# A change to a kernel

A Trainium2 kernel in Tile for eight cores. Each change is traced through the code before it is run; then its result is given, and at the end why.

## The inputs

From the reference program:

~~~python
kernel_name = 'mk_xattn_ffn_d2_seqx_r4_b75a77'
~~~

The reference program's inputs, by name, type and shape, before any split over the cores:

~~~text
x: bfloat16 [16, 256, 256]
ctx_1024: bfloat16 [16, 256, 256]
L0_ffn_gate_w: bfloat16 [256, 8]
L0_ffn_gate_b: bfloat16 [8]
L0_ffn_w1: bfloat16 [8, 256, 1024]
L0_ffn_b1: bfloat16 [8, 1024]
L0_ffn_w2: bfloat16 [8, 1024, 256]
L0_ffn_b2: bfloat16 [8, 256]
L1_xattn_w_q: bfloat16 [256, 256]
L1_xattn_w_kv: bfloat16 [512, 256]
L1_xattn_w_out: bfloat16 [256, 256]
L1_xattn_b_out: bfloat16 [256]
L1_ffn_w1: bfloat16 [1024, 256]
L1_ffn_b1: bfloat16 [1024]
L1_ffn_w2: bfloat16 [256, 1024]
L1_ffn_b2: bfloat16 [256]
~~~

## The kernel

This version passes the check below.

~~~python
import ml_dtypes
import numpy as np
from concourse import mybir
F32 = mybir.dt.float32
BF16 = mybir.dt.bfloat16
U32 = mybir.dt.uint32
F16 = mybir.dt.float16
ACTF = mybir.ActivationFunctionType
OP = mybir.AluOpType
AX = mybir.AxisListType
H, DK, D, E, FF, HID = 16, 16, 256, 8, 1024, 1024
EPS = 1e-5
def input_shard_spec():
    every = ("core_a", "core_b", "hbm")
    return {"x": (every, None, None), "ctx_1024": (every, None, None)}
def kernel(tc, ins, outs):
    nc = tc.nc
    V, S, G, T = nc.vector, nc.scalar, nc.gpsimd, nc.tensor
    out = outs[0]
    from contextlib import ExitStack
    with ExitStack() as stack, ExitStack() as stack2:
        cpool = stack.enter_context(tc.tile_pool(name="consts", bufs=1))
        wk = stack.enter_context(tc.tile_pool(name="work", bufs=2))
        ps = stack.enter_context(tc.psum_pool(name="psum", bufs=1))
        def const(shape, dt, name):
            return cpool.tile(shape, dt, name=name)
        xf = ins["x"][:, :, :].flatten_outer_dims()
        cf = ins["ctx_1024"][:, :, :].flatten_outer_dims()
        xsb = const([128, 4, D], BF16, "xsb")
        csb = const([128, 4, D], BF16, "csb")
        ctxT = const([128, 2, 512], BF16, "ctxT")
        wqT = const([128, 2, D], BF16, "wqT")
        wkvT = const([128, 2, 2 * D], BF16, "wkvT")
        woT = const([128, 2, D], BF16, "woT")
        w1fT = const([128, 2, HID], BF16, "w1fT")
        w2fT = const([128, 8, D], BF16, "w2fT")
        b1T = const([128, 1, 64], BF16, "b1T")
        par = (np.arange(128) // 16) % 2
        cst = np.concatenate([np.stack([1.0 - par, par], 1), np.tile(np.arange(8.0), (128, 1)),
                              np.full((128, 4), -0.5)], 1).astype(np.float32)
        cst_t = nc.inline_tensor(cst, name="c_misc")
        ident_t = nc.inline_tensor(np.eye(128).astype(ml_dtypes.bfloat16), name="c_ident")
        heads = np.arange(128) // 16
        same_t = nc.inline_tensor(np.concatenate([heads[:, None] == np.arange(8)[None], heads[:, None] == heads[None]],
                                                 1).astype(ml_dtypes.bfloat16), name="c_heads")
        same = const([128, 136], BF16, "same")
        cm = const([128, 14], F32, "cm")
        pmask, iota8, mhalf = cm[:, 0:2], cm[:, 2:10], cm[:, 10:14]
        identb = const([128, 128], BF16, "identb")
        gw = const([128, 2, E], BF16, "gw")
        gb = const([128, E], BF16, "gb")
        b2e = const([E, D], BF16, "b2e")
        bo = const([128, D], BF16, "bo")
        b2f = const([128, D], BF16, "b2f")
        b1f = const([128, HID], BF16, "b1f")
        w1_sb = [const([128, 2, FF], BF16, f"w1_{e}") for e in range(E)]
        w2_sb = [const([128, 8, D], BF16, f"w2_{e}") for e in range(E)]
        v0 = const([128, 4, H, 17], BF16, "v0")
        v1 = const([128, 4, H, 17], BF16, "v1")
        zero = const([128, 512], BF16, "zero")
        junk = const([128, 1], F32, "junk")
        low = const([128, 1], F32, "low")
        high = const([128, 1], F32, "high")
        ones = const([128, 128], BF16, "ones")
        ones8 = const([128, 128], BF16, "ones8")
        def load_expert(e):
            nc.sync.dma_start(out=w1_sb[e][:], in_=ins["L0_ffn_w1"][e, :, :].rearrange("(c p) f -> p c f", p=128))
            nc.sync.dma_start(out=w2_sb[e][:], in_=ins["L0_ffn_w2"][e, :, :].rearrange("(c p) d -> p c d", p=128))
        def load_rows(q, dst, src, hb):
            q.dma_start(out=dst[:, 2 * hb:2 * hb + 2, :],
                        in_=src[hb * 256:(hb + 1) * 256, :].rearrange("(b p) d -> p b d", p=128))
        G.memset(b1f[:], 0.0)
        load_rows(nc.sync, xsb, xf, 0)
        nc.sync.dma_start_transpose(out=ctxT[:], in_=cf)
        nc.scalar.dma_start(out=cm[:], in_=cst_t[:])
        nc.scalar.dma_start(out=identb[:], in_=ident_t[:])
        load_rows(nc.scalar, csb, cf, 0)
        load_rows(nc.scalar, xsb, xf, 1)
        load_rows(nc.scalar, csb, cf, 1)
        nc.sync.dma_start_transpose(out=wkvT[:], in_=ins["L1_xattn_w_kv"][:, :])
        nc.sync.dma_start_transpose(out=wqT[:], in_=ins["L1_xattn_w_q"][:, :])
        nc.sync.dma_start(out=gw[:], in_=ins["L0_ffn_gate_w"][:, :].rearrange("(c p) e -> p c e", p=128))
        nc.sync.dma_start(out=gb[:], in_=ins["L0_ffn_gate_b"][:].partition_broadcast(128))
        nc.sync.dma_start_transpose(out=b1T[:], in_=ins["L0_ffn_b1"][:, :].rearrange("e (c p) -> (e c) p", p=128))
        load_expert(0)
        load_expert(1)
        nc.sync.dma_start(out=same[:], in_=same_t[:])
        nc.sync.dma_start(out=b2e[:], in_=ins["L0_ffn_b2"][:, :])
        nc.sync.dma_start(out=bo[:], in_=ins["L1_xattn_b_out"][:].partition_broadcast(128))
        nc.sync.dma_start(out=b2f[:], in_=ins["L1_ffn_b2"][:].partition_broadcast(128))
        nc.sync.dma_start(out=b1f[0:1, :], in_=ins["L1_ffn_b1"][:].unsqueeze(0))
        for e in range(2, E):
            load_expert(e)
        nc.sync.dma_start_transpose(out=woT[:], in_=ins["L1_xattn_w_out"][:, :])
        nc.sync.dma_start_transpose(out=w1fT[:], in_=ins["L1_ffn_w1"][:, :])
        nc.sync.dma_start_transpose(out=w2fT[:], in_=ins["L1_ffn_w2"][:, :])
        x1 = const([128, 4, D], F32, "x1")
        acc = const([128, 4, D], F32, "acc")
        x3 = x1
        send = [const([128, D], BF16, f"send{i}") for i in range(4)]
        k1T = const([128, 2, 512], BF16, "k1T")
        w2q = const([128, 8, D], F16, "w2q")
        bqh = const([128, D], F16, "bqh")
        b1c = const([128, 64], F32, "b1c")
        def mm(shape, dt=F32):
            return ps.tile(shape, dt, name="mm", tag="mm", bufs=2)
        def ln_stats(src, nb, mv, i):
            if i == 0:
                mv.append(wk.tile([128, nb, 6], F32, name="st", tag="st"))
                mv.append(wk.tile([128, nb, 2], F32, name="mv", tag="mv"))
            V.bn_stats(out=mv[0][:, i, :], in_=src[:, i, :])
            V.bn_aggr(out=mv[1][:, i, :], in_=mv[0][:, i, :])
        def layernorm(src, nb, dst, scale=1.0, mv=None):
            if mv is None:
                mv = []
                for i in range(nb):
                    ln_stats(src, nb, mv, i)
            mv = mv[1]
            rs = wk.tile([128, nb], F32, name="rs", tag="rs")
            G.tensor_scalar(out=rs[:], in0=mv[:, :, 1], scalar1=EPS, scalar2=scale ** -2, op0=OP.add, op1=OP.mult)
            G.tensor_tensor(out=rs[:], in0=rs[:], in1=mhalf[:, :nb], op=OP.pow)
            for i in range(nb):
                V.tensor_scalar(out=dst[:, i, :], in0=src[:, i, :], scalar1=mv[:, i, 0:1], scalar2=rs[:, i:i + 1],
                                op0=OP.subtract, op1=OP.mult)
        def transposes(src, nb):
            t = mm([128, 1024], BF16)
            for c in range(2):
                for i in range(nb):
                    o = (c * nb + i) * 128
                    T.transpose(t[:, o:o + 128], src[:, i, c * 128:(c + 1) * 128], identb[:])
            return t[:, :2 * nb * 128].rearrange("p (c n) -> p c n", c=2)
        def masked(psrc, qm):
            for c in range(2):
                for k in range(2):
                    V.tensor_scalar(out=qm[c][:, k, :], in0=psrc[:, c, :], scalar1=pmask[:, k:k + 1],
                                    scalar2=None, op0=OP.mult)
        def warm(func):
            S.activation(out=junk[:], in_=pmask[:, 0:1], func=func)
        def qtiles(nq):
            return [wk.tile([128, 2, nq], BF16, name=f"qm{c}", tag=f"qm{c}", bufs=3) for c in range(2)]
        def quant43(src, dst, shape, how):
            u = wk.tile(shape, F32, name="fq_u", tag="fqu", bufs=3)
            s = wk.tile(shape, F32, name="fq_s", tag="fqs", bufs=3)
            if how == "w":
                V.scalar_tensor_tensor(out=u[:], in0=src, scalar=-1.0, in1=src, op0=OP.mult, op1=OP.max)
                V.tensor_scalar(out=u[:], in0=u[:], scalar1=2.0 ** -6, scalar2=2.0 ** 28, op0=OP.max, op1=OP.mult)
                V.scalar_tensor_tensor(out=s[:], in0=src, scalar=2.0 ** 8, in1=u[:], op0=OP.mult, op1=OP.add)
            else:
                if "a" in how:
                    S.activation(out=u[:], in_=src, func=ACTF.Relu, scale=2.0 ** 20, bias=low[:])
                    S.activation(out=u[:], in_=u[:], func=ACTF.Identity, bias=high[:])
                else:
                    V.tensor_scalar(out=u[:], in0=src, scalar1=2.0 ** 2, scalar2=2.0 ** 20, op0=OP.max, op1=OP.mult)
                V.scalar_tensor_tensor(out=s[:], in0=src, scalar=0.0, in1=u[:], op0=OP.max, op1=OP.add)
            (G if "p" in how else V).tensor_tensor(out=dst, in0=s[:], in1=u[:], op=OP.subtract)
        def attention(qm, kT, vaug, b0, nb, avs, busy=0):
            nq = nb * 128
            kc, vb = (b0 // 2) * 256, (b0 // 2) * 2
            units = [(c, rp, kb) for c in range(2) for rp in range(2) for kb in range(2)]
            exs = {}
            def qk(u):
                c, rp, kb = units[u]
                sc = ps.tile([128, 2, 512], F32, name="sc", tag="sc", bufs=2)
                for j in range(2):
                    r = (2 * rp + j) * 32
                    T.matmul(sc[:, j, :2 * nq], lhsT=kT[r:r + 32, c, kc + kb * 128:kc + kb * 128 + 128],
                             rhs=qm[c][r:r + 32, :, :], start=True, stop=True)
                ex = wk.tile([128, 2, 512], BF16, name="ex", tag="ex", bufs=3)
                S.activation(out=ex[:, :, :2 * nq], in_=sc[:, :, :2 * nq], func=ACTF.Exp, scale=0.25)
                exs[u] = ex
            def av(u):
                c, rp, kb = units[u]
                ex = exs.pop(u)
                if u == 0:
                    for i in range(nb):
                        avs.append(ps.tile([128, 512], F32, name=f"av{i}", tag="av", bufs=2)[:, :])
                for j in range(2):
                    for par in range(2):
                        h = c * 8 + (2 * rp + j) * 2 + par
                        for i in range(nb):
                            T.matmul(avs[i][:, h * 17:(h + 1) * 17],
                                     lhsT=ex[:, j, par * nq + i * 128:par * nq + (i + 1) * 128],
                                     rhs=vaug[:, vb + kb, h, :], start=(u == 0 and j == 0 and par == 0),
                                     stop=(u == 7 and j == 1 and par == 1), skip_group_check=True)
                for _ in range(busy):
                    T.matmul(avs[0][:, 272:512], lhsT=zero[:, 0:128], rhs=zero[:, 0:240], start=False, stop=False,
                             skip_group_check=True)
            return [(lambda u=u: qk(u), lambda u=u: av(u)) for u in range(8)]
        def safe_attention(qm, kT, vaug, b0, nb, avs, busy=0):
            kc, vb = (b0 // 2) * 256, (b0 // 2) * 2
            def head(h):
                c, r = h // 8, (h % 8) // 2 * 32
                if h == 0:
                    for i in range(nb):
                        avs.append(ps.tile([128, 512], F32, name=f"sav{i}", tag="av", bufs=2)[:, :])
                for i in range(nb):
                    sc = mm([128, 256])
                    T.matmul(sc[:], lhsT=qm[c][r:r + 32, h % 2, i * 128:(i + 1) * 128], rhs=kT[r:r + 32, c, kc:kc + 256],
                             start=True, stop=True)
                    nm = wk.tile([128, 1], F32, name="nm", tag="nm")
                    V.reduce_max(out=nm[:], in_=sc[:], axis=AX.X)
                    V.tensor_scalar(out=nm[:], in0=nm[:], scalar1=-0.25, scalar2=None, op0=OP.mult)
                    pr = wk.tile([128, 256], BF16, name="pr", tag="pr")
                    S.activation(out=pr[:], in_=sc[:], func=ACTF.Exp, scale=0.25, bias=nm[:])
                    t = ps.tile([128, 2, 128], BF16, name="spt", tag="sc", bufs=2)
                    for kb in range(2):
                        T.transpose(t[:, kb, :], pr[:, kb * 128:(kb + 1) * 128], identb[:])
                    pT = wk.tile([128, 2, 128], BF16, name="pT", tag="pT")
                    V.tensor_copy(out=pT[:], in_=t[:])
                    for kb in range(2):
                        T.matmul(avs[i][:, h * 17:(h + 1) * 17], lhsT=pT[:, kb, :], rhs=vaug[:, vb + kb, h, :],
                                 start=(h == 0 and kb == 0), stop=(h == H - 1 and kb == 1), skip_group_check=True)
            return [lambda h=h: head(h) for h in range(H)]
        def normalize(avs, dsts):
            rcs = []
            for av in avs:
                a = av[:, :H * 17].rearrange("p (h d) -> p h d", d=17)
                rcs.append(wk.tile([128, H, 1], F32, name="rc", tag="rc"))
                V.reciprocal(out=rcs[-1][:], in_=a[:, :, 16:17])
            for av, rc, dst in zip(avs, rcs, dsts):
                a = av[:, :H * 17].rearrange("p (h d) -> p h d", d=17)
                V.tensor_tensor(out=dst, in0=a[:, :, 0:16], in1=rc[:].to_broadcast([128, H, 16]), op=OP.mult)
        def attn0(g, attention=attention):
            b0, nb = 2 * g, 2
            xn = wk.tile([128, nb, D], BF16, name="xn", tag="xn")
            layernorm(xsb[:, b0:b0 + nb, :], nb, xn)
            qm = qtiles(nb * 128)
            avs = []
            def begin():
                masked(transposes(xn, nb), qm)
            def end():
                nrm = [wk.tile([128, H, 16], F32, name="nrm", tag="nrm") for _ in range(nb)]
                normalize(avs, [n[:] for n in nrm])
                for i in range(nb):
                    V.tensor_tensor(out=x1[:, b0 + i, :], in0=nrm[i][:].rearrange("p h d -> p (h d)"),
                                    in1=xsb[:, b0 + i, :], op=OP.add)
            return [begin], attention(qm, ctxT, v0, b0, nb, avs, 2 * g), [end]
        def prep_kv():
            def kstep(oc):
                p = ps.tile([128, 2, 512], F32, name="kp", tag="sc", bufs=2)[:, 0, :]
                for c in range(2):
                    T.matmul(p, lhsT=wkvT[:, c, oc * 128:(oc + 1) * 128], rhs=ctxT[:, c, :],
                             start=(c == 0), stop=(c == 1))
                S.activation(out=k1T[:, oc, :], in_=p, func=ACTF.Copy)
            def vstep(b):
                p = mm([128, D])
                for c in range(2):
                    T.matmul(p[:], lhsT=ctxT[:, c, b * 128:(b + 1) * 128], rhs=wkvT[:, c, D:],
                             start=(c == 0), stop=(c == 1))
                V.tensor_copy(out=v1[:, b, :, 0:16], in_=p[:].rearrange("p (h d) -> p h d", h=H))
            return [lambda: kstep(0), lambda: kstep(1)] + [lambda b=b: vstep(b) for b in range(4)]
        def prep_ffn():
            def wstep(k):
                quant43(w2fT[:, 2 * k:2 * k + 2, :], w2q[:, 2 * k:2 * k + 2, :], [128, 2, 256], "w")
            return [lambda k=k: wstep(k) for k in range(4)]
        def route(b0, nb):
            st = {}
            nq = nb * 128
            w = wk.tile([128, nb, E], F32, name="wr", tag="wr")
            xT = wk.tile([128, 2, nq], BF16, name="xT", tag="xT")
            def ln():
                xnf = wk.tile([128, nb, D], F32, name="xnf", tag="xnf", bufs=1)
                layernorm(x1[:, b0:b0 + nb, :], nb, xnf)
                st["hi"] = hi = wk.tile([128, nb, D], BF16, name="hi", tag="xn")
                st["lo"] = lo = wk.tile([128, nb, D], BF16, name="lo", tag="lo", bufs=1)
                V.tensor_copy(out=hi[:], in_=xnf[:])
                V.tensor_tensor(out=lo[:], in0=xnf[:], in1=hi[:], op=OP.subtract)
            def thi():
                V.tensor_copy(out=xT[:], in_=transposes(st["hi"], nb))
            def tlo():
                st["xTl"] = xTl = wk.tile([128, 2, nq], BF16, name="xTl", tag="xTl", bufs=1)
                V.tensor_copy(out=xTl[:], in_=transposes(st["lo"], nb))
            def logits():
                lgp = mm([128, nb, E])
                for i in range(nb):
                    k = 0
                    for src in (xT, st["xTl"]):
                        for c in range(2):
                            T.matmul(lgp[:, i, :], lhsT=src[:, c, i * 128:(i + 1) * 128], rhs=gw[:, c, :],
                                     start=(k == 0), stop=(k == 3))
                            k += 1
                lg = wk.tile([128, nb, E], F32, name="lg", tag="lg")
                V.tensor_tensor(out=lg[:], in0=lgp[:], in1=gb[:].unsqueeze(1).to_broadcast([128, nb, E]), op=OP.add)
                m1 = wk.tile([128, nb, 8], F32, name="m1", tag="m1")
                i1 = wk.tile([128, nb, 8], U32, name="i1", tag="i1")
                fi = wk.tile([128, nb, 2], F32, name="fi", tag="fi")
                oh = wk.tile([128, nb, E], F32, name="oh", tag="oh")
                for i in range(nb):
                    V.max(out=m1[:, i, :], in_=lg[:, i, :])
                    V.max_index(out=i1[:, i, :], in_max=m1[:, i, :], in_values=lg[:, i, :])
                V.tensor_copy(out=fi[:], in_=i1[:, :, 0:2])
                dd = wk.tile([128, nb], F32, name="dd", tag="dd")
                V.tensor_tensor(out=dd[:], in0=m1[:, :, 1], in1=m1[:, :, 0], op=OP.subtract)
                st["dd"], st["fi"], st["oh"] = dd, fi, oh
            def weights():
                dd, fi, oh = st["dd"], st["fi"], st["oh"]
                th = wk.tile([128, nb], F32, name="th", tag="th")
                S.activation(out=th[:], in_=dd[:], func=ACTF.Tanh, scale=0.5)
                w1c = wk.tile([128, nb], F32, name="w1c", tag="w1c")
                w2c = wk.tile([128, nb], F32, name="w2c", tag="w2c")
                V.tensor_scalar(out=w1c[:], in0=th[:], scalar1=-0.5, scalar2=0.5, op0=OP.mult, op1=OP.add)
                V.tensor_scalar(out=w2c[:], in0=th[:], scalar1=0.5, scalar2=0.5, op0=OP.mult, op1=OP.add)
                for i in range(nb):
                    V.tensor_scalar(out=oh[:, i, :], in0=iota8, scalar1=fi[:, i, 0:1], scalar2=w1c[:, i:i + 1],
                                    op0=OP.is_equal, op1=OP.mult)
                    V.tensor_scalar(out=w[:, i, :], in0=iota8, scalar1=fi[:, i, 1:2], scalar2=w2c[:, i:i + 1],
                                    op0=OP.is_equal, op1=OP.mult)
                V.tensor_tensor(out=w[:], in0=w[:], in1=oh[:], op=OP.add)
                st["wb"] = wb = wk.tile([128, nb, E], BF16, name="wb", tag="wb")
                V.tensor_copy(out=wb[:], in_=w[:])
            def bias():
                t = mm([128, 1024], BF16)
                for i in range(nb):
                    T.transpose(t[:E, i * 128:(i + 1) * 128], st["wb"][:, i, :], identb[:])
                st["wT"] = wT = wk.tile([E, nq], BF16, name="wT", tag="wT")
                V.tensor_copy(out=wT[:], in_=t[:E, :nq])
            def bias2():
                p = mm([128, nb, D])
                for i in range(nb):
                    T.matmul(p[:, i, :], lhsT=st["wT"][:, i * 128:(i + 1) * 128], rhs=b2e[:], start=True, stop=True)
                V.tensor_tensor(out=acc[:, b0:b0 + nb, :], in0=p[:], in1=acc[:, b0:b0 + nb, :], op=OP.add)
            return xT, w, [ln, thi, tlo, logits, weights], [bias, bias2]
        def moe(b0, nb, xT, w):
            nq = nb * 128
            hs = {}
            def stage1(e, t):
                if t == 0:
                    hs[e] = wk.tile([128, 8, nq], BF16, name="hT", tag="hT")
                p = ps.tile([128, 4, nq], F32, name="hp", tag="sc", bufs=2)
                for j in range(4):
                    fc = t * 4 + j
                    for c in range(2):
                        T.matmul(p[:, j, :], lhsT=w1_sb[e][:, c, fc * 128:(fc + 1) * 128], rhs=xT[:, c, :],
                                 start=(c == 0), stop=(c == 1))
                for j in range(4):
                    fc = t * 4 + j
                    S.activation(out=hs[e][:, fc, :], in_=p[:, j, :], func=ACTF.Gelu,
                                 bias=b1c[:, e * 8 + fc:e * 8 + fc + 1])
            def stage2(e, i):
                p = mm([128, D])
                for fc in range(8):
                    T.matmul(p[:], lhsT=hs[e][:, fc, i * 128:(i + 1) * 128], rhs=w2_sb[e][:, fc, :],
                             start=(fc == 0), stop=(fc == 7))
                V.scalar_tensor_tensor(out=acc[:, b0 + i, :], in0=p[:], scalar=w[:, i, e:e + 1],
                                       in1=(acc if e else x1)[:, b0 + i, :], op0=OP.mult, op1=OP.add)
            steps = []
            for e in range(E):
                for t in range(2):
                    steps.append(lambda e=e, t=t: stage1(e, t))
                    if e and (e < E - 1 or nb == 1):
                        if t < nb:
                            steps.append(lambda e=e, t=t: stage2(e - 1, t))
                    elif e and t:
                        steps.append(lambda e=e: stage2(e - 1, 0))
            steps.append(lambda: stage2(E - 1, 0))
            for e in (E - 2, E - 1):
                for i in range(1, nb):
                    steps.append(lambda e=e, i=i: stage2(e, i))
            return steps
        def attn1(b0, nb, attention=attention, busy=2):
            nq = nb * 128
            qm = qtiles(nq)
            st = {}
            avs = []
            def stats(i):
                ln_stats(acc[:, b0:b0 + nb, :], nb, st.setdefault("mv", []), i)
            def ln():
                st["xn"] = xn = wk.tile([128, nb, D], BF16, name="xn2", tag="xn2", bufs=2)
                layernorm(acc[:, b0:b0 + nb, :], nb, xn, 1.0, st["mv"])
                for i in range(nb):
                    G.tensor_tensor(out=acc[:, b0 + i, :], in0=acc[:, b0 + i, :], in1=bo[:], op=OP.add)
            def tr():
                st["xT"] = xT = wk.tile([128, 2, nq], BF16, name="x2T", tag="x2T", bufs=2)
                V.tensor_copy(out=xT[:], in_=transposes(st["xn"], nb))
            def q():
                p = mm([128, 2, nq])
                for oc in range(2):
                    for c in range(2):
                        T.matmul(p[:, oc, :], lhsT=wqT[:, c, oc * 128:(oc + 1) * 128], rhs=st["xT"][:, c, :],
                                 start=(c == 0), stop=(c == 1))
                masked(p[:], qm)
            def nrm():
                st["o"] = o = wk.tile([128, nb, D], BF16, name="o", tag="o")
                normalize(avs, [o[:, i, :].rearrange("p (h d) -> p h d", h=H) for i in range(nb)])
            def otr():
                st["oT"] = oT = wk.tile([128, 2, nq], BF16, name="oT", tag="oT", bufs=2)
                V.tensor_copy(out=oT[:], in_=transposes(st["o"], nb))
            def oproj():
                pp = mm([128, nb, D])
                for i in range(nb):
                    for c in range(2):
                        T.matmul(pp[:, i, :], lhsT=st["oT"][:, c, i * 128:(i + 1) * 128], rhs=woT[:, c, :],
                                 start=(c == 0), stop=(c == 1))
                V.tensor_tensor(out=x3[:, b0:b0 + nb, :], in0=pp[:], in1=acc[:, b0:b0 + nb, :], op=OP.add)
            return [lambda i=i: stats(i) for i in range(nb)] + [ln, tr, q], attention(qm, k1T, v1, b0, nb, avs, busy), [nrm, otr, oproj]
        def ffn1(b0, nb, how):
            nq = nb * 128
            st = {}
            def ln():
                st["xn"] = xn = wk.tile([128, nb, D], BF16, name="xn3", tag="xn3", bufs=2)
                layernorm(x3[:, b0:b0 + nb, :], nb, xn, 256.0)
            def tr():
                st["xT"] = xT = wk.tile([128, 2, nq], BF16, name="x3T", tag="x3T", bufs=3)
                if b0:
                    S.activation(out=xT[:], in_=transposes(st["xn"], nb), func=ACTF.Copy)
                else:
                    V.tensor_copy(out=xT[:], in_=transposes(st["xn"], nb))
            def up(i, t):
                if i == 0 and t == 0:
                    st["hq"] = wk.tile([128, 8, nq], F16, name="hq", tag="hq", bufs=2)
                tok = slice(i * 128, (i + 1) * 128)
                p = ps.tile([128, 2, 512], F32, name="up", tag="sc", bufs=2)[:, 0, :] if t == 0 else \
                    ps.tile([128, 512], F32, name="up", tag="av", bufs=2)[:, :]
                p = p.rearrange("p (j q) -> p j q", j=4)
                for j in range(4):
                    fc = 4 * t + j
                    for c in range(2):
                        T.matmul(p[:, j, :], lhsT=w1fT[:, c, fc * 128:(fc + 1) * 128], rhs=st["xT"][:, c, tok],
                                 start=(c == 0), stop=False)
                    T.matmul(p[:, j, :], lhsT=b1f[:, fc * 128:(fc + 1) * 128], rhs=ones8[:], start=False, stop=True)
                quant43(p, st["hq"][:, 4 * t:4 * t + 4, tok], [128, 4, 128], how[2 * i + t])
            def down(i):
                p = mm([128, D])
                for fc in range(8):
                    T.matmul(p[:], lhsT=st["hq"][:, fc, i * 128:(i + 1) * 128], rhs=w2q[:, fc, :],
                             start=(fc == 0), stop=(fc == 7))
                y = wk.tile([128, D], F16, name="y", tag="y")
                V.scalar_tensor_tensor(out=y[:], in0=p[:], scalar=2.0 ** -16, in1=bqh[:], op0=OP.mult, op1=OP.add)
                V.tensor_tensor(out=send[b0 + i][:], in0=y[:], in1=x3[:, b0 + i, :], op=OP.add)
            return [ln, tr], [lambda i=i, t=t: up(i, t) for i in range(nb) for t in range(2)], \
                [lambda i=i: down(i) for i in range(nb)]
        def run(steps):
            for f in steps:
                f()
        def idle(n, tag="mm"):
            p = ps.tile([128, 2, 512], F32, name="idle", tag="sc", bufs=2)[:, 0, :] if tag == "sc" else mm([128, 512])
            for _ in range(n):
                T.matmul(p[:, :256], lhsT=zero[:, 0:128], rhs=zero[:, 0:256], start=True, stop=True)
        def place(main, at, first=0):
            for k, f in enumerate(main):
                if k < first:
                    continue
                for h in at.pop(k, []):
                    h()
                f()
            for k in sorted(at):
                run(at[k])
        def pipe(units, ahead=2):
            steps = [u[0] for u in units[:ahead]]
            for k, u in enumerate(units):
                if k + ahead < len(units):
                    steps.append(units[k + ahead][0])
                steps.append(u[1])
            return steps
        gstat = const([128, 3], BF16, "gstat")
        gvf = const([128, 16], BF16, "gvf")
        gall = const([128, 8, 16], BF16, "gall")
        gint = const([128, 1], mybir.dt.int32, "gint")
        def guard():
            st = {}
            def squares(j):
                st[j] = sq = wk.tile([128, 1024], BF16, name="sq", tag="ex", bufs=3)
                k = (csb, k1T)[j][:].rearrange("p a b -> p (a b)")
                G.tensor_tensor(out=sq[:], in0=k, in1=k, op=OP.mult)
            def norms0():
                n = wk.tile([128, 64], F32, name="gn0", tag="gn0", bufs=1)
                V.reduce_sum(out=n[:], in_=st[0][:].rearrange("p (h d) -> p h d", d=16), axis=AX.X)
                V.reduce_max(out=gstat[:, 1:2], in_=n[:], axis=AX.X)
            def norms1(c):
                if c == 0:
                    st["n"] = wk.tile([8, 2], F32, name="gn", tag="gn", bufs=1)
                p = mm([8, 512])
                T.matmul(p[:], lhsT=same[:, 0:8], rhs=st[1][:, c * 512:(c + 1) * 512], start=True, stop=True)
                V.reduce_max(out=st["n"][:, c:c + 1], in_=p[:], axis=AX.X)
            def gram():
                p = mm([128, 2, 128])
                for oc in range(2):
                    for c in range(2):
                        T.matmul(p[:, oc, :], lhsT=wqT[:, c, oc * 128:(oc + 1) * 128],
                                 rhs=wqT[:, c, oc * 128:(oc + 1) * 128], start=(c == 0), stop=(c == 1))
                st["g"] = gm = wk.tile([128, 2, 128], BF16, name="gm", tag="gm", bufs=1)
                for oc in range(2):
                    V.tensor_tensor(out=gm[:, oc, :], in0=p[:, oc, :], in1=same[:, 8:136], op=OP.mult)
            def gram2():
                p = mm([128, 2, 128])
                for oc in range(2):
                    T.matmul(p[:, oc, :], lhsT=st["g"][:, oc, :], rhs=st["g"][:, oc, :], start=True, stop=True)
                ab = wk.tile([128, 2, 128], F32, name="gab", tag="gab", bufs=1)
                V.tensor_copy(out=ab[:], in_=p[:])
                V.scalar_tensor_tensor(out=ab[:], in0=ab[:], scalar=-1.0, in1=ab[:], op0=OP.mult, op1=OP.max)
                r = wk.tile([128, 2], F32, name="gr", tag="gr", bufs=1)
                V.reduce_sum(out=r[:], in_=ab[:], axis=AX.X)
                V.tensor_tensor(out=gstat[:, 0:1], in0=r[:, 0:1], in1=r[:, 1:2], op=OP.max)
            def rows():
                V.reduce_max(out=gstat[0:8, 2:3], in_=st["n"][:], axis=AX.X)
                p = mm([1, 3, 128])
                for j in range(3):
                    T.matmul(p[:, j, :], lhsT=gstat[:, j:j + 1], rhs=identb[:], start=True, stop=True)
                m = wk.tile([1, 3], F32, name="gm3", tag="gm3", bufs=1)
                V.reduce_max(out=m[:], in_=p[:], axis=AX.X)
                V.tensor_tensor(out=m[:, 0:1], in0=m[:, 0:1], in1=m[:, 2:3], op=OP.mult)
                V.tensor_tensor(out=m[:, 0:1], in0=m[:, 0:1], in1=m[:, 2:3], op=OP.mult)
                V.tensor_scalar(out=m[:, 0:1], in0=m[:, 0:1], scalar1=9e4, scalar2=None, op0=OP.is_le)
                V.tensor_scalar(out=m[:, 1:2], in0=m[:, 1:2], scalar1=300.0, scalar2=m[:, 0:1], op0=OP.is_le,
                                op1=OP.mult)
                st["v"] = v = wk.tile([1, 16], BF16, name="gv", tag="gv", bufs=1)
                V.tensor_scalar(out=v[:], in0=m[:, 1:2].to_broadcast([1, 16]), scalar1=-1.0, scalar2=1.0, op0=OP.mult,
                                op1=OP.add)
            def spread():
                p = mm([128, 16])
                T.matmul(p[:], lhsT=ones[0:1, 0:128], rhs=st["v"][:], start=True, stop=True)
                V.tensor_copy(out=gvf[:], in_=p[:])
                inc = cc.remote_dma_broadcast_einops(gall[:], gvf[:], remote_sem=cc.sems[4], repeat="R p f -> S p R f")
                cc.wait_inc(cc.sems[4], inc, acquire=[gall[:]])
            def flag():
                m = wk.tile([128, 1], F32, name="gf", tag="gf", bufs=1)
                V.reduce_max(out=m[:], in_=gall[:].rearrange("p r f -> p (r f)"), axis=AX.X)
                V.tensor_copy(out=gint[:], in_=m[:])
            return [lambda: squares(0), lambda: squares(1), norms0, gram, gram2, lambda: norms1(0), lambda: norms1(1), rows,
                    spread, flag]
        def redo():
            for g in range(2):
                a, m, e = attn0(g, safe_attention)
                run(a + m + e)
                xT, w, ra, rb = route(2 * g, 2)
                run(ra + moe(2 * g, 2, xT, w) + rb)
                a, m, e = attn1(2 * g, 2, safe_attention)
                run(a + m + e)
                a, u, d = ffn1(2 * g, 2, [""] * 4)
                run(a + u + d)
            with tc.collective(replica_groups=[list(range(8))], shared_outs=[e[:] for e in every], sems=4) as cc:
                for k in range(4):
                    gather(cc, k)
        every = [const([128, 8, D], BF16, f"every{b}") for b in range(4)]
        of = out[:, :, :].flatten_outer_dims().rearrange("(r b p) d -> p r b d", p=128, b=4)
        def gather(cc, b):
            inc = cc.remote_dma_broadcast_einops(every[b][:], send[b][:], remote_sem=cc.sems[b],
                                                 repeat="R p f -> S p R f")
            cc.wait_inc(cc.sems[b], inc, acquire=[every[b][:]])
            for h in range(2):
                q = nc.scalar if b == 3 and h else nc.sync
                q.dma_start(out=of[:, 4 * h:4 * h + 4, b], in_=every[b][:, 4 * h:4 * h + 4])
        def start():
            V.memset(zero[:], 0.0)
            V.memset(ones[:], 1.0)
            G.memset(ones8[:], 256.0)
            G.memset(low[:], -2.0 ** 22)
            G.memset(high[:], 2.0 ** 22)
            G.memset(gstat[:], 0.0)
            G.memset(v0[:, :, :, 16:17], 1.0)
            p = mm([128, 512])
            for _ in range(9):
                T.matmul(p[:], lhsT=zero[:, 0:128], rhs=zero[:], start=True, stop=True)
        def vcopy(g):
            c4 = csb[:, 2 * g:2 * g + 2, :].rearrange("p b (h d) -> p b h d", h=H)
            G.tensor_copy(out=v0[:, 2 * g:2 * g + 2, :, 0:16], in_=c4)
        with tc.manual_schedule(engines={mybir.EngineType.PE, mybir.EngineType.Activation,
                                         mybir.EngineType.Pool}):
            with tc.manual_schedule(engines={mybir.EngineType.DVE}):
                start()
                kv = prep_kv()
                a0b, a0m, a0e = attn0(0)
                vcopy(0)
                run(a0b)
                run(kv[:2])
                a1b, a1m, a1e = attn0(1)
                vcopy(1)
                G.tensor_copy(out=b1c[:], in_=b1T[:, 0, :])
                G.tensor_copy(out=bqh[:], in_=b2f[:])
                G.memset(v1[:, :, :, 16:17], 1.0)
                xT0, w0, r0a, r0b = route(0, 2)
                place(pipe(a0m + a1m), {
                    2: kv[2:4], 8: a1b, 18: a0e, 20: r0a[:1], 30: r0a[1:2]})
            warm(ACTF.Gelu)
            run(a1e)
            xT1, w1_, r1a, r1b = route(2, 2)
            pf = prep_ffn()
            gd = guard()
            m0 = moe(0, 2, xT0, w0)
            m1 = moe(2, 2, xT1, w1_)
            r0a[2]()
            idle(4, "sc")
            place(m0, {1: r0a[3:4], 2: r0a[4:], 5: r1a[:1], 7: r0b[:1], 8: r0b[1:], 9: r1a[1:2],
                       10: r1a[2:3], 11: r1a[3:4], 12: r1a[4:], 17: r1b[:1], 19: kv[4:5], 21: kv[5:],
                       13: gd[:1] + pf[:1], 16: pf[1:2], 18: gd[1:2] + pf[2:3], 20: pf[3:4], 22: gd[2:3], 25: gd[3:4],
                       28: gd[4:5]})
            q0b, q0m, q0e = attn1(0, 2)
            f0a, f0u, f0d = ffn1(0, 2, ["ap", "ap", "ap", "ap"])
            t1b, t1m, t1e = attn1(2, 2)
            f1a, f1u, f1d = ffn1(2, 2, ["", "ap", "ap", ""])
            run(q0b[:3])
            cc = stack2.enter_context(tc.collective(replica_groups=[list(range(8))], shared_outs=[e[:] for e in every + [gall]],
                                                    sems=5))
            m1[0]()
            n = len(m1) - 1
            units = pipe(q0m + t1m)
            place(m1[1:], {5: q0b[3:4], 7: q0b[4:5], 8: [r1b[1]], 11: gd[5:6], 14: gd[6:7], 17: gd[7:8], 22: gd[8:9],
                           n - 3: [lambda: warm(ACTF.Exp)] + units[:2], n - 2: t1b[:1]})
            run(t1b[1:3])
            place(units, {11: t1b[3:4], 13: t1b[4:5], 18: q0e[:1] + [lambda: idle(10)], 21: q0e[1:2],
                          23: q0e[2:3] + f0a[:1], 30: f0a[1:2]}, 2)
            t1e[0]()
            f0u[0]()
            t1e[1]()
            f0u[1]()
            t1e[2]()
            f1a[0]()
            run(f0u[2:])
            f0d[0]()
            gather(cc, 0)
            f1a[1]()
            idle(6)
            run(f1u[:2])
            f0d[1]()
            gather(cc, 1)
            run(f1u[2:])
            idle(2)
            f1d[0]()
            gather(cc, 2)
            idle(2)
            f1d[1]()
            gather(cc, 3)
            stack2.close()
            gd[9]()
        with tc.If(nc.values_load(gint[0:1, 0:1], min_val=0, max_val=1)):
            redo()
~~~

## The check

Each version is built for the chip and then run in the instruction-level simulator with its race detector on. The run must end, and the outputs must be finite and agree with the reference within bounds. A version can fail by a data race, a semaphore race, a deadlock, NaN or inf, wrong values, a read of memory that it has not written, or a refusal by the build. The simulator fills memory that was never written with NaN and refuses most reads of bytes that still belong to an earlier tile. Tile gives a tile its slot at its first write; tiles of one tag take their slots in the order in which the code first writes them, while other ready work may be reordered; a deadlock over slots is found when the kernel is built.

## Change 1, to the kernel above

~~~diff
--- before.py
+++ after.py
@@ -234,7 +234,7 @@
                 for i in range(nb):
                     V.tensor_tensor(out=x1[:, b0 + i, :], in0=nrm[i][:].rearrange("p h d -> p (h d)"),
                                     in1=xsb[:, b0 + i, :], op=OP.add)
-            return [begin], attention(qm, ctxT, v0, b0, nb, avs, 2 * g), [end]
+            return [begin], attention(qm, ctxT, v0, b0, nb, avs, 1), [end]
         def prep_kv():
             def kstep(oc):
                 p = ps.tile([128, 2, 512], F32, name="kp", tag="sc", bufs=2)[:, 0, :]
@@ -456,10 +456,11 @@
         gvf = const([128, 16], BF16, "gvf")
         gall = const([128, 8, 16], BF16, "gall")
         gint = const([128, 1], mybir.dt.int32, "gint")
-        def guard():
+        def guard(after):
             st = {}
             def squares(j):
                 st[j] = sq = wk.tile([128, 1024], BF16, name="sq", tag="ex", bufs=3)
+                G.tensor_copy(out=sq[:, 0:8], in_=after[:, 0, :])
                 k = (csb, k1T)[j][:].rearrange("p a b -> p (a b)")
                 G.tensor_tensor(out=sq[:], in0=k, in1=k, op=OP.mult)
             def norms0():
@@ -570,17 +571,16 @@
                 G.memset(v1[:, :, :, 16:17], 1.0)
                 xT0, w0, r0a, r0b = route(0, 2)
                 place(pipe(a0m + a1m), {
-                    2: kv[2:4], 8: a1b, 18: a0e, 20: r0a[:1], 30: r0a[1:2]})
+                    2: kv[2:4], 8: a1b, 18: a0e, 20: r0a[:1], 26: r0a[1:3], 30: r0a[3:4]})
             warm(ACTF.Gelu)
+            r0a[4]()
             run(a1e)
             xT1, w1_, r1a, r1b = route(2, 2)
             pf = prep_ffn()
-            gd = guard()
+            gd = guard(w1_)
             m0 = moe(0, 2, xT0, w0)
             m1 = moe(2, 2, xT1, w1_)
-            r0a[2]()
-            idle(4, "sc")
-            place(m0, {1: r0a[3:4], 2: r0a[4:], 5: r1a[:1], 7: r0b[:1], 8: r0b[1:], 9: r1a[1:2],
+            place(m0, {3: r0b[:1], 4: r0b[1:], 5: r1a[:1], 9: r1a[1:2],
                        10: r1a[2:3], 11: r1a[3:4], 12: r1a[4:], 17: r1b[:1], 19: kv[4:5], 21: kv[5:],
                        13: gd[:1] + pf[:1], 16: pf[1:2], 18: gd[1:2] + pf[2:3], 20: pf[3:4], 22: gd[2:3], 25: gd[3:4],
                        28: gd[4:5]})
~~~

### Trace

1. The diff, hunk by hunk.
 - `attn0`: the `busy` argument goes from `2 * g` (0 for g=0, 2 for g=1) to `1`. It touches the count of zero matmuls into `avs[0][:, 272:512]`, PSUM tag `av`.
 - `guard(after)`: adds `G.tensor_copy(out=sq[:, 0:8], in_=after[:, 0, :])` in `squares`, touching tag `ex` and an F32 tile of tag `wr`.
 - First `place`: `30: r0a[1:2]` becomes `26: r0a[1:3], 30: r0a[3:4]`. `thi`, `tlo` and `logits` move into the inner manual block (tags `mm`, `xT`, `xTl`, `lg`, `m1`, `i1`, `fi`, `dd`).
 - `r0a[4]()` (`weights`) now follows `warm(ACTF.Gelu)`.
 - `guard(w1_)` replaces `guard()`.
 - `r0a[2]()` and `idle(4, "sc")` are removed here. In `place(m0, ...)`, keys 1 and 2 disappear, and `r0b[:1]`, `r0b[1:]` move from keys 7, 8 to 3, 4 (tag `mm`, `wT`, `acc`).

2. The busy matmuls. For g=0 one matmul now follows each `av(u)`, `lhsT=zero[:, 0:128]`, `rhs=zero[:, 0:240]`, `start=False`. `zero` is written by `V.memset(zero[:], 0.0)` in `start()`. Does it disturb the attention sums? The groups use columns h*17 to h*17+16, the last being 271, and the filler uses 272 to 511. The tile is 512 F32 = 2048 bytes, one bank. The first `start=True` comes at u=0, j=0, par=0, before any filler, and clears the bits of the bank. The Trainium skill's PSUM page says that a matmul without `first_mm` overwrites where the bit is clear and adds where it is set, so the filler writes zeros first and adds zeros later. It carries no `start`, so it clears no bits of the other columns. `normalize` reads only `av[:, :H * 17]`, columns 0 to 271. Closed.

3. The steps of the first `place`. `pipe` on 16 units gives 2 + 14*2 + 2 = 32 steps, indices 0 to 31, so keys 26 and 30 are reached. `r0a` is `[ln, thi, tlo, logits, weights]`. `ln` is at 20, after `a0e` at 18 wrote `x1[:, 0:2, :]`. At 26 `thi` reads `st["hi"]` and `tlo` reads `st["lo"]`, both set by `ln`. At 30 `logits` reads `xT` and `st["xTl"]`. Each read follows its write. `gw` and `gb` come from sync DMAs that wait on nothing in this block.

4. Slots for the moved steps. Tag `mm` has two slots. The two `transposes` tiles and `lgp` are each read by a DVE instruction issued right after them: the copy to `xT`, the copy to `xTl`, the add into `lg`. Could a cycle form with the manual DVE order? PE's third `mm` write waits for the first copy, which needs only PE work already issued. Tags `lo`, `xTl` and `xnf` have one slot, and route 1 writes them only from key 5 of `place(m0)` onward, after route 0's readers are issued. No cycle.

5. `weights` after the warm-up. `dd`, `fi` and `oh` are in `st` from `logits`. `oh` is first written in `weights` with `is_equal` against `iota8`, before the add `w + oh`. `wb` is written there too. Then `m0` may read `w0`. Closed.

6. The removed `idle(4, "sc")` allocated one `sc` tile with no reader. `r0a[2]()` is still run once, at 26. Nothing waits on either removed call.

7. `guard(w1_)`. Who writes `w1_[:, 0, :]` before the first read? `weights` of route 1 is `r1a[4:]` at key 12, and `squares(0)` is `gd[:1]` at key 13, so the write is traced first. `squares(1)` is at 18. The copy reads F32 [128, 8] in SBUF and writes BF16 [128, 8] of SBUF, which GpSimd may do. Does Pool wait on itself? Its own part of route 1, the `layernorm` G ops at key 5, stands before the copy. The following `G.tensor_tensor(out=sq[:], ...)` rewrites all 1024 columns, so the copied values do not survive. Both write the same partitions, and Tile orders the two writes. The value of `w1_` therefore serves only as an ordering edge. Closed.

8. The moved `r0b`. `bias` at key 3 transposes `st["wb"][:, i, :]`, written by `weights` before `place(m0)`, and writes `wT`. That is fine. `bias2` runs at key 4 and does
 `V.tensor_tensor(out=acc[:, b0:b0 + nb, :], in0=p[:], in1=acc[:, b0:b0 + nb, :], op=OP.add)`,
 with b0=0, nb=2: it reads `acc[:, 0:2, :]`. Has all of that been written by then?

9. The list of `moe(0, 2, ...)` by hand.
 - e=0: index 0 is `stage1(0,0)`, index 1 is `stage1(0,1)`. No `stage2`, since `if e and ...` is false.
 - e=1: t=0 gives index 2 `stage1(1,0)` and index 3 `stage2(0,0)`. t=1 gives index 4 `stage1(1,1)` and index 5 `stage2(0,1)`.
 - A middle trip, e=2: indices 6 to 9, `stage1(2,0)`, `stage2(1,0)`, `stage1(2,1)`, `stage2(1,1)`.
 - e=7: `stage1(7,0)` at 26, `stage1(7,1)` at 27, `stage2(6,0)` at 28, then `stage2(7,0)`, `stage2(6,1)`, `stage2(7,1)`.
 `place` runs the steps of `at[k]` before `main[k]`. At key 4, only index 3 of the `stage2` calls has run, so `acc[:, 0, :]` is written and `acc[:, 1, :]` is not. The old keys 7 and 8 both came after index 5, which is why they were right.

10. Does some other line write `acc[:, 1, :]` earlier? `acc = const([128, 4, D], F32, "acc")` has no memset. Its other writers are later `stage2` calls, `bias2` itself and `attn1`'s `ln`, which runs after `place(m0)`. No DMA writes it. Could DVE reordering outside the inner manual block put `stage2(0,1)` first? `bias2` is traced first and touches the same bytes, so the dependency holds `stage2(0,1)` behind it. The read of unwritten bytes is met on every schedule.

11. What follows. The bytes are NaN in the simulator, so `bias2` would put NaN into `acc[:, 1, :]`. `stage2(0,1)` then overwrites that block, because at e=0 `in1=(acc if e else x1)[:, b0 + i, :]` takes `x1`. The NaN does not reach later steps, yet the bias term for token block 1 is lost, which is wrong for that block unless `L0_ffn_b2` is zero. Both are consequences of `bias2` at key 4, behind the unwritten read.

12. Route 1's bias steps are unchanged: `r1b[:1]` at 17 of `place(m0)`, `r1b[1]` at key 8 of `place(m1[1:])`, before `m1` index 9, hence after `m1` index 5. That order is right.

13. Weighing. The filler matmuls, the moved routing steps and the Pool ordering copy close. The certain fault is `bias2` at key 4, which reads `acc[:, 1, :]` two steps before its first write. NaN on the way and a dropped bias come after it, from the same `bias2` at key 4. The forecast is a refused read of memory never written, with a NaN report as the nearest alternative.

Verdict before the run: it reads memory that it has not written, or goes out of bounds (chance of passing: 3 in 100).

### Result

The version read memory that it had not written, or went out of bounds.

~~~text
concourse.bass_interp.WorkerFailure: Worker process crashed during simulation: 1 (exit code 1), 2 (exit code 1), 3 (exit code 1), 4 (exit code 1), 5 (exit code 1), 6 (exit code 1), 7 (exit code 1), 8 (exit code 1)
Worker 1 raised RuntimeError: Attempt to read data for sbuf tensor acc_183 (id: 49) accessed memory that's partially uninitialized
(The other workers' errors are in this exception's `raised`, and on stderr.)
~~~

## Trying a fix

Steps 8 to 10 found this fault: `acc_183` (id 49) is the tile `acc`, and the partly uninitialized part is `acc[:, 1, :]`, read by `bias2` at key 4. A repair can trace `bias2` after `stage2(0, 1)` at index 5; key 6 does so while staying earlier than the old key 8.

~~~diff
--- before.py
+++ after.py
@@ -581,5 +581,5 @@
             m0 = moe(0, 2, xT0, w0)
             m1 = moe(2, 2, xT1, w1_)
-            place(m0, {3: r0b[:1], 4: r0b[1:], 5: r1a[:1], 9: r1a[1:2],
+            place(m0, {3: r0b[:1], 5: r1a[:1], 6: r0b[1:], 9: r1a[1:2],
                        10: r1a[2:3], 11: r1a[3:4], 12: r1a[4:], 17: r1b[:1], 19: kv[4:5], 21: kv[5:],
                        13: gd[:1] + pf[:1], 16: pf[1:2], 18: gd[1:2] + pf[2:3], 20: pf[3:4], 22: gd[2:3], 25: gd[3:4],
~~~

At key 6 both `stage2(0, 0)` at index 3 and `stage2(0, 1)` at index 5 stand before `bias2`, so `acc[:, 0:2, :]` is fully written and neither block loses its bias. `wT` still comes from key 3. The number of `mm` tiles stays the same, two slots, each read at once. What remains is a fault hidden behind the crash: the earlier routing, the extra filler matmuls or the Pool copy of `w1_`. The code shows none. Chance of passing: 91 in 100.

The patched version passed the check.

The run confirms that `bias2` at key 6 finds both blocks of `acc` written and that the outputs agree; the patched version was not run on a chip. The patch cures the fault and gives up two steps of the earlier placing of `bias2`. Keys 7 and 8 also stand after index 5 and would serve. The filler count, the moved routing and the Pool copy passed together; no run tested one alone.

## Why change 1 failed

The rule is the kernel's own order plus the check's ban on reading unwritten memory: an update in place needs a first write of its whole slice traced before it. The original key 8 gave `bias2` that, standing behind index 5. By the code, a chip would also be harmed: `stage2(0, 1)` would overwrite block 1 from `x1` and drop its `b2e` term, wrong wherever that term is not zero.

The trace in hindsight. The forecast was right, and steps 8 to 10 decided it.

Step 1 is false in saying that `thi` moves into the inner manual block: it already stood there under key 30, and only `tlo` and `logits` move in.

Step 6 is false in "Nothing waits on either removed call": `logits` reads `st["xTl"]`, which `r0a[2]()` writes. The removal is safe because the call now runs at key 26, before `logits` at key 30.

Step 9 is too broad in "both came after index 5, which is why they were right": `bias` reads `wb`, not `acc`, so only `bias2` needed index 5. The patched version runs `bias` at key 3 and passes.

The lost bias of step 11 is absent from the patched version. Its pass also settles, for the simulator and for the hunks taken together, the doubts over the filler matmuls, the moved routing steps and the Pool copy.

To carry over. When a step that reads and updates an accumulator is moved within an interleaved step list, expand the list by index and check that every block in its slice has had its first write, and that no later step overwrites the block without reading it. A memset would meet the first check and not the second.
